# A change to a kernel

A Trainium2 kernel in raw Bass. Each change is traced through the code before it is run; then its result is given, and at the end why.

## The inputs

From the reference program:

~~~python
kernel_name = 'mk_macaron_d1_jaxref_r8_43d6f5'
~~~

The reference program's inputs, by name, type and shape:

~~~text
L0_attn_x: float32 [4, 1024, 256]
L0_attn_w_q: float32 [256, 256]
L0_attn_w_k: float32 [256, 256]
L0_attn_w_v: float32 [256, 256]
L0_attn_w_o: float32 [256, 256]
L0_attn_gate: float32 [1]
L0_attn_memories: float32 [4, 256, 256]
L0_attn_memory_norms: float32 [4, 256]
L0_ffn_w_gate: float32 [1024, 256]
L0_ffn_w_up: float32 [1024, 256]
L0_ffn_w_down: float32 [256, 1024]
~~~

## The kernel

This version passes the check below. Parts that the changes do not touch are left out, as marked.

~~~python
from contextlib import ExitStack
import concourse.bass as bass
from concourse import mybir
F32 = mybir.dt.float32
F32R = mybir.dt.float32r
BF16 = mybir.dt.bfloat16
ALU = mybir.AluOpType
ACT = mybir.ActivationFunctionType
AX = mybir.AxisListType
P = 128
B, S, D, F = 4, 1024, 256, 1024
HEADS, HD, MEM = 16, 16, 4
# ... lines 13 to 15 left out
CW = CT * P
CHUNKS = TILES // CT
DK = D // P
# ... lines 19 to 21 left out
GROUPS, GH = 4, 4
# ... lines 23 to 34 left out
    def __init__(self, sem, credit=0, step=1):
        self.sem, self.credit, self.step = sem, credit, step
    def after(self, i):
        return (i + (self.credit + 1)) * self.step
# ... lines 39 to 41 left out
def quads():
    out = []
    for qc, kbs in enumerate(((0, 1, 2, 3), (4, 0, 5, 1, 6, 2, 7, 3))):
        for kb in kbs:
            q0 = max(qc * CW, kb * P)
            out.append((qc, kb, (qc + 1) * CW - q0, kb >= qc * CT))
    return out
QUADS = quads()
NQ = len(QUADS)
FIRST_QUAD, LAST_QUAD = (0, CT), (CT - 1, NQ - 1)
DIAG = [sum(q[3] for q in QUADS[:i]) for i in range(NQ)]
# ... lines 53 to 67 left out
def masked_by_dve(G, u):
    in_front = G == 0 or G == 1 and u < NU0
# ... lines 70 to 78 left out
def timeline(next1, next2):
    walk1 = [(1, u) for u in range(NU0, NU)] * next1 + [(2, u) for u in range(NU0)] * next2
    walk2 = []
    for i in range(1, NQ + next1):
        walk2 += [("scores2", i, 0), ("scores2", i, 1), ("pv", i - 1)]
        if i == MAX0 and next1:
            walk2.append(("maxrows", 1, 0))
    walk2 += [("pv", NQ - 1)] * (not next1)
    if not next1:
        for phase, quad in enumerate(BEGIN):
            walk2.insert(walk2.index(("scores2", quad, 0)), ("begin", phase))
        walk2.insert(-1, ("begin", len(BEGIN)))
# ... lines 91 to 95 left out
    read, probs = [900, 1800], {0: 2500}
    while walk2 or units < len(walk1):
        ready = ring[-RING]
        if walk2:
# ... lines 100 to 102 left out
            elif step[0] == "pv":
                ready = max(probs[step[1]], o_free if step[1] in FIRST_QUAD else 0)
            elif step[0] == "begin":
                ready = t
            elif units < RING:
# ... lines 108 to 124 left out
        if step[0] == "scores2":
            _, _, w, diag = QUADS[step[1] % NQ]
# ... lines 127 to 133 left out
        elif step[0] == "pv":
            t += 4 * QUADS[step[1]][2] * PE_COL + 60
            if step[1] in LAST_QUAD:
                act = max(act, t + HOP) + CW * ACT_COL + ACT_STEP
                o_free = act + HOP
        elif step[0] == "begin":
# ... lines 140 to 168 left out
        for step, _, n in steps:
# ... lines 170 to 187 left out
def build(nc, x, wg, wu, wd, wq, wk, wv, wo, memT, norms, gate, out):
    ctx = ExitStack()
    with ctx:
        def sem(name):
            return ctx.enter_context(nc.semaphore(name))
        def sb(name, shape, dt=F32, where=ctx):
            return where.enter_context(nc.sbuf_tensor(name, shape, dt))
# ... lines 195 to 214 left out
        xT = pair("xT", [P, DK, CW])
# ... lines 216 to 257 left out
        with ExitStack() as r:
# ... lines 259 to 265 left out
            Osb = sb("Osb", [P, 2, CW], F32, r)
            den = sb("den", [P, HEADS * S // P], F32, r)
            with ExitStack() as f2:
                oT = pair("oT", [P, DK, CW], f2)
                o_in = sb("o_in", [P, 2, DK, CW], F32, f2)
                gated2 = sb("gated2", [P, 2, CW], F32, f2)
            slot(1)
            PT = sb("PT", [P, 2 * GH, CW], F32, r)
# ... lines 274 to 281 left out
        bank = [ctx.enter_context(nc.psum_tensor(f"bank{i}", [P, CW], F32)) for i in range(4)]
# ... lines 283 to 292 left out
        class Ln:
            def __init__(self, tag, xT):
                self.xT = xT
# ... lines 296 to 298 left out
                self.xn_done, self.xTr_done = sem("xn_done" + tag), sem("xTr_done" + tag)
                self.xh_done, self.xl_done = sem("xh_done" + tag), sem("xl_done" + tag)
        ln_f, ln_p = Ln("_f", xT), Ln("_p", xTp)
        class Ffn:
            def __init__(self, tag):
# ... lines 304 to 312 left out
                if self.second:
                    self.o_in = Tally(sem("o_in_done"), 0, 16)
                    self.o_div = Tally(sem("o_div"))
                    self.oh, self.ol = Tally(sem("oh")), Tally(sem("ol"))
# ... lines 317 to 321 left out
        ffn1, ffn2 = Ffn("1"), Ffn("2")
# ... lines 323 to 334 left out
        raw_ready, raw_step = Tally(sem("raw_ready")), sem("raw_step")
        rawT_done, raw_turned = Tally(sem("rawT_done")), Tally(sem("raw_turned"))
        rel_ready, rexp_done, rmax_done = Tally(sem("rel_ready")), Tally(sem("rexp_done")), Tally(sem("rmax_done"))
        am_ready, am_done = Tally(sem("am_ready")), Tally(sem("am_done"), 2)
        am_step = sem("am_step")
        scaled_done, sum_step, sum_done = Tally(sem("scaled_done")), sem("sum_step"), Tally(sem("sum_done"), 2)
        stack_in = [Tally(sem(f"stack_in{g}"), 0, 16 * 18) for g in range(GROUPS)]
        v_in = [Tally(sem(f"v_in{g}"), 0, 16) for g in range(GROUPS)]
        k_ones = [sem(f"k_ones{g}") for g in range(GROUPS)]
        ones_ok, ones_out = sem("ones_ok"), sem("ones_out")
        s_ready, ring_free = Tally(sem("s_ready")), Tally(sem("ring_free"))
        slots_ok, mx_done = sem("slots_ok"), Tally(sem("mx_done"))
        st_ready, p_done = Tally(sem("st_ready")), Tally(sem("p_done"), 2)
        masked, pv_done = Tally(sem("masked")), Tally(sem("pv_done"), 2)
        mT_ready = Tally(sem("mT_ready"), 1)
        mh_done = Tally(sem("mh_done"))
        neg_done, neg_rest = Tally(sem("neg_done")), sem("neg_rest")
        mm_done, ml_done = Tally(sem("mm_done")), Tally(sem("ml_done"))
        mrow_in = [Tally(sem(f"mrow_in{i}"), 1, 16 * 3) for i in range(2)]
        o_out = Tally(sem("o_out"), 1)
        O_out = [Tally(sem(f"O_out{qc}"), 1, 16) for qc in range(2)]
        def apart(eng):
            eng.nop(nofuse=True)
        def dve_stats(dve, ln, n, chunk):
            if not first(n):
                dve.wait_ge(ln.mv_done, n * CT)
                dve.wait_ge(ln.ve_done, n)
                apart(dve)
            for t in range(CT):
                if first(n) and t % 2 == 0:
                    dve.wait_ge(x0_in[t // 2], 16)
                dve.bn_stats(ln.stats[:, t, :], X[:, chunk * CT + t, :]).then_inc(ln.st_done, 1)
            for t in range(CT):
                dve.wait_ge(ln.st_done, n * CT + (t + 1))
                apart(dve)
                dve.bn_aggr(ln.mv[:, t, :], ln.stats[:, t, :]).then_inc(ln.mv_done, 1)
        def pool_rstd(pool, ln, n):
            pool.wait_ge(ln.mv_done, n * CT + CT)
            if not first(n):
                pool.wait_ge(ln.rs_done, n)
            apart(pool)
            pool.tensor_scalar(ln.veps[:, :], ln.mv[:, :, 1], LN_EPS, None, ALU.add).then_inc(ln.ve_done, 1)
            pool.wait_ge(ln.ve_done, n + 1)
            if not first(n):
                pool.wait_ge(ln.xn_done, n * CT)
            pool.tensor_tensor(ln.rstd[:, :], ln.veps[:, :], neg_half[:, :], ALU.pow).then_inc(ln.rs_done, 1)
        def dve_norm(dve, ln, n, chunk):
            dve.wait_ge(ln.rs_done, n + 1)
            if not first(n):
                dve.wait_ge(ln.xTr_done, n * DK)
            for t in range(CT):
                dve.tensor_scalar(xn[:, t, :], X[:, chunk * CT + t, :], ln.mv[:, t, 0:1], ln.rstd[:, t:t + 1],
                                  ALU.subtract, ALU.mult).then_inc(ln.xn_done, 1)
        def pe_xT(pe, ln, n, at):
            pe.wait_ge(ln.xn_done, n * CT + CT)
            if not first(n):
                pe.wait_ge(ln.xl_done, n * DK)
            for k in range(DK):
                for t in range(CT):
                    last = pe.transpose(at[k][:, t * P:(t + 1) * P], xn[:, t, k * P:(k + 1) * P], ident[:, :])
                last.then_inc(ln.xTr_done, 1)
        def pe_first_xT(pe):
            for _ in range(WARM):
                pe.matmul(bank[3][:, 0:P], ident[:, :], ident[:, :], start=True, stop=True)
            for t in range(CT):
                pe.wait_ge(ln_f.xn_done, t + 1)
                for k in range(DK):
                    last = pe.transpose(bank[k][:, t * P:(t + 1) * P], xn[:, t, k * P:(k + 1) * P], ident[:, :])
                    if t == CT - 1:
                        last.then_inc(ln_f.xTr_done, 1)
        def pe_first_up(pe):
            for w, dst, ready, free in ((wgs, half(0), ffn1.g_ready, ffn1.silu_done),
                                        (wus, half(2), ffn1.u_ready, ffn1.mul_done)):
                pe.wait_ge(free.sem, free.after(-2))
                for n, (a, b, k) in enumerate(((0, 0, 0), (1, 0, 0), (0, 0, 1), (1, 0, 1), (0, 1, 0), (0, 1, 1))):
                    pe.wait_ge(*((ln_f.xl_done, k + 1) if b else (ln_f.xh_done, k + 1)))
                    last = pe.matmul(dst, w[a][:, k, 0:P], xT[b][:, k, :], start=n == 0, stop=n == 2 * 3 - 1)
                last.then_inc(ready.sem, 1)
        def act_xT(act, ln, n, at):
# ... lines 414 to 419 stand in the diff
                dve.tensor_tensor(ln.xT[1][:, k, :], at[k][:, :], ln.xT[0][:, k, :].bitcast(F32),
                                  ALU.subtract).then_inc(ln.xl_done, 1)
        def products(pe, dst, w, x_, wi, xi, nk):
            n = 0
            for k in range(nk):
                for a, b in ((0, 0), (0, 1), (1, 0)):
                    last = pe.matmul(dst, wi(w[a], k), xi(x_[b], k), start=n == 0, stop=n == 3 * nk - 1)
                    n += 1
            return last
        def up_bank(f, c, j):
            if f.second and first(c) and j == 0:
                return bank[3][:, :], bank[0][:, :]
            return half(j % 2), half(2 + j % 2)
        def pe_up(pe, f, c, j):
            i = c * FK + j
            g_bank, u_bank = up_bank(f, c, j)
            for w, dst, ready, free in ((wgs, g_bank, f.g_ready, f.silu_done),
                                        (wus, u_bank, f.u_ready, f.mul_done)):
                pe.wait_ge(free.sem, free.after(i - 2))
                products(pe, dst, w, xT, lambda a, k: a[:, k, j * P:(j + 1) * P],
                         lambda a, k: a[:, k, :], DK).then_inc(ready.sem, 1)
        def pe_ffn_up(pe, f, c, more):
            for j in range(1 if first(c) else 0, FK):
                pe_up(pe, f, c, j)
        def pe_down(pe, f, c, t, dst):
            for j in range(FK):
                if t == 0:
                    pe.wait_ge(f.lo_done.sem, f.lo_done.after(c * FK + j))
                for n, (a, b) in enumerate(((0, 0), (0, 1), (1, 0))):
                    last = pe.matmul(dst, gT[a][:, j, t * P:(t + 1) * P], wds[b][:, j, :],
                                     start=j == 0 and n == 0, stop=j == FK - 1 and n == 2)
            last.then_inc(f.d_ready.sem, 1)
        def pe_ffn_down(pe, f, c, t):
            pe.wait_ge(f.x_done.sem, f.x_done.after(f.down_at(c) + t - 2))
            pe_down(pe, f, c, t, bank[2 + t % 2][:, 0:D])
        def proj_bank(c, t):
            return bank[(0 if t % 2 else 3) if first(c) else 2 + t % 2]
        def pe_proj(pe, f, c):
            for t in range(CT):
                dst = proj_bank(c, t)[:, 0:D]
                pe.wait_ge(f.x_done.sem, f.x_done.after(f.proj_at(c) + t - 2))
                pe.wait_ge(f.ol.sem, f.ol.after(c * DK + (DK - 1)))
                products(pe, dst, oT, wos, lambda a, k: a[:, k, t * P:(t + 1) * P],
                         lambda a, k: a[:, k, :], DK).then_inc(f.d_ready.sem, 1)
        def pe_ffn(pe, f, c, n_next):
            pe_ffn_up(pe, f, c, n_next is not None)
            if n_next is not None:
                pe_proj(pe, f, c + 1)
            for t in range(CT):
                if n_next is not None and t == CT - 1:
                    pe_xT(pe, ln_f, n_next, bank)
                pe_ffn_down(pe, f, c, t)
        def act_silu(act, f, c, j):
            i = c * FK + j
            act.wait_ge(f.g_ready.sem, f.g_ready.after(i))
            free = f.mul_done if f.second else f.lo_done
            act.wait_ge(free.sem, free.after(i - 2))
            act.activation(silu[:, j % 2, :], up_bank(f, c, j)[0], ACT.Silu).then_inc(f.silu_done.sem, 1)
        def act_hi(act, f, c, j):
            act.wait_ge(f.mul_done.sem, f.mul_done.after(c * FK + j))
            if j == 0:
                act.wait_ge(f.d_ready.sem, f.d_ready.after(c * 2 * CT + (CT - 1) if f.second else c * CT - 1))
            act.activation(gT[0][:, j, :], f.gated[:, j % 2, :], ACT.Copy).then_inc(f.hi_done.sem, 1)
        def act_ffn(act, f, c, n_next):
            for j in range(FK):
                act_silu(act, f, c, j)
                if j:
                    act_hi(act, f, c, j - 1)
                if n_next is not None and j == 4:
                    act_proj(act, f, c + 1)
            act_hi(act, f, c, FK - 1)
            if n_next is not None:
                act_xT(act, ln_f, n_next, bank)
        def act_proj(act, f, c):
            for k in range(DK):
                act.wait_ge(f.o_div.sem, f.o_div.after(c * DK + k))
                act.activation(oT[0][:, k, :], o_in[:, 0, k, :], ACT.Copy).then_inc(f.oh.sem, 1)
        def dve_proj_div(dve, f, c):
            dve.wait_ge(f.o_in.sem, f.o_in.after(c * 2 * HEADS + (2 * HEADS - 1)))
            for k in range(DK):
                dve.scalar_tensor_tensor(o_in[:, 0, k, :], o_in[:, 0, k, :], g_loc[:, 0:1], o_in[:, 1, k, :],
                                         ALU.mult, ALU.mult).then_inc(f.o_div.sem, 1)
# ... lines 502 to 504 left out
        def dve_proj_lo(dve, f, c):
            for k in range(DK):
                dve.wait_ge(f.oh.sem, f.oh.after(c * DK + k))
                dve.tensor_tensor(oT[1][:, k, :], o_in[:, 0, k, :], oT[0][:, k, :].bitcast(F32),
# ... lines 509 to 521 left out
        def dve_ffn(dve, f, c, n_next, next_chunk):
# ... lines 523 to 530 left out
            if n_next is not None:
                dve_residual(dve, f, next_chunk, f.proj_at(c + 1), 1.0)
                dve.wait_ge(f.x_done.sem, f.x_done.after(f.proj_at(c + 1) + (CT - 1)))
                dve_stats(dve, ln_f, n_next, next_chunk)
                dve_down(dve, f, c, (0, 1))
                dve_norm(dve, ln_f, n_next, next_chunk)
                dve_down(dve, f, c, (2,))
                dve_xT(dve, ln_f, n_next, bank)
# ... lines 539 to 541 left out
        def dve_down(dve, f, c, ts):
            for t in ts:
                i = f.down_at(c) + t
                dve.wait_ge(f.d_ready.sem, f.d_ready.after(i))
                dve.scalar_tensor_tensor(X[:, c * CT + t, :], bank[2 + t % 2][:, 0:D], 0.5,
# ... lines 547 to 551 left out
        def pool_ffn(pool, f, c, n_next):
            for j in range(FK):
                pool_lo(pool, f, c, j)
            if n_next is not None:
                pool_rstd(pool, ln_f, n_next)
        LAST = CHUNKS - 1
        tail_bank = [half(i) for i in range(4)]
        main_bank = [bank[i][:, :] for i in range(4)]
# ... lines 560 to 583 left out
        ring_at = [bank[0], bank[1], bank[3]]
# ... lines 585 to 593 left out
        def max_rows(eng, b, g, i):
            G = b * GROUPS + g
            for s, done in enumerate((mh_done, mm_done, ml_done)):
                eng.wait_ge(done.sem, done.after(2 * G + i))
# ... lines 598 to 602 left out
        def _(sp):
# ... lines 604 to 657 left out
            def load(b, g):
# ... lines 659 to 662 left out
                for i in range(6):
                    rows = slice(i * HD, (i + 1) * HD)
                    for qc in range(2):
                        sp.dma_start(Q[g][rows, qc, :, :], rows_of(q_parts, Q_ROWS[i], qc * CW, CW)).then_inc(done, 16)
# ... lines 667 to 687 left out
            for t in O_out:
                t.give(sp)
            def load_o(b, cc):
                sp.wait_ge(r_out.sem, r_out.after(b))
                for head in range(HEADS):
                    rows = slice(head % (HEADS // DK) * HD, (head % (HEADS // DK) + 1) * HD)
                    cols = slice(cc * CW, (cc + 1) * CW)
                    sp.dma_start(o_in[rows, 0, head // (HEADS // DK), :],
                                 o_dram[b, head // GH, head % GH, 0, :, cols]).then_inc(ffn2.o_in.sem, 16)
                    sp.dma_start(o_in[rows, 1, head // (HEADS // DK), :],
                                 r_dram[b, head, cols].partition_broadcast(HD)).then_inc(ffn2.o_in.sem, 16)
            def load_sums(b):
                for t in O_out:
# ... lines 701 to 710 left out
            def store_o(G, qc):
                sp.wait_ge(o_out.sem, o_out.after(2 * G + qc))
                sp.dma_start(o_dram[G // GROUPS, G % GROUPS, :, :, :, qc * CW:(qc + 1) * CW].rearrange(
                    "h r e q -> (h r e) q"), Osb[:, qc, :]).then_inc(O_out[qc].sem, 16)
            def core_turn(b, last=False):
                plan = turns(last)
                for g in range(GROUPS):
                    G = b * GROUPS + g
                    if G:
                        store_o(G - 1, 1)
                    if first(G):
                        max_rows(sp, *after_groups(b, g, 1), 0)
                    if not (last and g > 0):
                        if not first(G):
                            sp.wait_ge(pv_done.sem, pv_done.after(G * NQ - 1))
                        load(*after_groups(b, g, 3))
                    if not first(G) and not (last and g == GROUPS - 1):
# ... lines 728 to 732 left out
                    elif b and g == 1:
                        store_sums(b - 1)
                    store_o(G, 0)
                    if not (last and g == GROUPS - 1):
                        max_rows(sp, *after_groups(b, g, 1), 1)
                    else:
                        sp.wait_ge(ffn2.ol.sem, ffn2.ol.after(DK - 1))
# ... lines 740 to 750 left out
            def ffn2_pair(b, last=False):
                for cc in range(2):
                    c = b * 2 + cc
                    if not last:
                        sp.wait_ge(ffn2.ol.sem, ffn2.ol.after((c + 1) * DK + (DK - 1)))
# ... lines 756 to 759 left out
                    for t in range(0, CT, n):
                        tiles = slice(c * CT + t, c * CT + t + n)
                        sp.wait_ge(ffn2.x_done.sem, ffn2.x_done.after(ffn2.down_at(c) + t + n - 1))
                        sp.dma_start(out_v[:, tiles, :], X[:, tiles, :]).then_inc(ffn2.stored, 16)
            for b in range(B):
                ffn2_pair(b, b == B - 1)
            sp.wait_ge(ffn2.stored, 16 * (CHUNKS - 1 + CT))
        @block.gpsimd
        def _(pool):
# ... lines 769 to 777 left out
            pool_rstd(pool, ln_f, 0)
            for t in (ffn1.lo_done, ffn2.lo_done, pl_done, sl_done):
# ... lines 780 to 791 left out
            for c in range(CHUNKS):
# ... lines 793 to 795 left out
                for j in range(FK):
# ... lines 797 to 810 left out
                    if j == 2 and c < LAST:
                        pool_rstd(pool, ln_f, c + 1)
# ... lines 813 to 856 left out
            def causal(G, i, pair):
                if QUADS[i % NQ][3]:
                    pool.wait_ge(p_done.sem, p_done.after((G * NQ + i) * 2 + pair))
# ... lines 860 to 864 left out
            def core_turn(b, last=False):
                plan = turns(last)
                for g in range(GROUPS):
                    G = b * GROUPS + g
                    for step, a, n in plan[g]:
                        if step == "scores2":
                            causal(G, *a)
                        elif step == "maxrows":
                            row_parts(*after_groups(b, g, a[0]), a[1])
                        elif step == "begin" and a[0] == 2:
                            pool_rstd(pool, ln_f, CHUNKS)
# ... lines 876 to 898 left out
            for c in range(CHUNKS - 1):
                pool_ffn(pool, ffn2, c, c + (CHUNKS + 1))
            pool_ffn(pool, ffn2, CHUNKS - 1, None)
        @block.scalar
        def _(act):
            for t in (ffn1.silu_done, ffn2.silu_done):
# ... lines 905 to 978 left out
                act.activation(rawT_sb[:, :], raw_bank(k)[0:MEM, :], ACT.Copy,
                               accum_out=sums[:, k % 2:k % 2 + 1]).then_inc(rawT_done.sem, 1)
            def memory_softmax(b):
                act.wait_ge(rmax_done.sem, rmax_done.after(b))
                act.activation(rexp[:, :], rel[:, :], ACT.Exp, bias=rmax[:, 0:1],
                               accum_out=rsum[:, 0:1]).then_inc(rexp_done.sem, 1)
            up_part(0)
            act_xT(act, ln_f, 0, bank)
            for c in range(CHUNKS):
                k = c - 1
                for j in range(FK):
                    act_silu(act, ffn1, c, j)
                    if j:
                        act_hi(act, ffn1, c, j - 1)
                    if c == 0:
                        weights(j)
                    if k == 0 and j < CT:
                        memories_wo(j)
                    if k >= 0:
                        if j == 3:
                            act_xT(act, ln_p, k, xT_bank(k))
                        elif j == 4:
                            queries(k)
                        elif j == 5:
                            values(k, (0, 1))
                        elif j == 6:
                            values(k, (2, 3))
                            high(k, 2)
                            high(k, 3)
                act_hi(act, ffn1, c, FK - 1)
                if c < LAST:
                    act_xT(act, ln_f, c + 1, main_bank[0:2])
                if k >= 0:
                    norms_T(k)
                    middle(k, 2)
                    middle(k, 3)
                if c == 0:
                    act.activation(gate_e[:, :], gate_sb[:, :], ACT.Exp, scale=-1.0).then_inc(gate_step, 1)
                if k >= 0 and k % 2:
                    memory_softmax(k // 2)
            act_xT(act, ln_p, LAST, xT_bank(LAST))
            queries(LAST)
            values(LAST, range(CT))
            keys(LAST)
            norms_T(LAST)
            memory_softmax(B - 1)
            def memory_scale(t):
                act.wait_ge(am_ready.sem, am_ready.after(((B - 1) * BT + t) * 2 + 1))
                act.wait_ge(sum_done.sem, sum_done.after(t - 2))
                for m in (2, 3):
                    act.activation(scaled(t, m), mem_bank(B - 1, t)[1][:, m % 2 * D:(m % 2 + 1) * D], ACT.Copy,
                                   scale=coef[:, t, m:m + 1]).then_inc(scaled_done.sem, 1)
            act.wait_ge(ffn1.d_ready.sem, ffn1.d_ready.after(CHUNKS * CT - 1))
            act.wait_ge(raw_step, B * RAW)
            for t in range(BT):
                memory_scale(t)
            p_done.give(act)
            o_out.give(act)
            def negated_rows(b, g, i, n):
                m = 2 * (b * GROUPS + g) + i
                act.wait_ge(mT_ready.sem, mT_ready.after(m))
                act.wait_ge(ml_done.sem, ml_done.after(m - 2))
                act.activation(mx_rest[:, i, :], ring_at[ring_bank(n)][0:MX, 0:P], ACT.Copy,
                               scale=-1.0).then_inc(neg_done.sem, 1)
            def exps(G, i, pair):
                w = QUADS[i % NQ][2]
                if pair == 0:
                    act.wait_ge(pv_done.sem, pv_done.after(G * NQ + i - 2))
                act.wait_ge(st_ready.sem, st_ready.after((G * NQ + i) * 2 + pair))
                st = big[pair][:, :].rearrange("p (h q) -> p h q", h=2)
                h0 = (i % 2) * GH + 2 * pair
                act.activation(PT[:, h0:h0 + 2, 0:w], st[:, :, 0:w], ACT.Exp, scale=SCALE).then_inc(p_done.sem, 1)
            def core_turn(b, last=False):
                plan = turns(last)
                for g in range(GROUPS):
                    G = b * GROUPS + g
                    for step, a, n in plan[g]:
                        if step == "maxrows":
# ... lines 1057 to 1067 stand in the diff
                            act.activation(Osb[:, qc, :], bank[2][:, :], ACT.Copy).then_inc(o_out.sem, 1)
            act.wait_ge(sum_done.sem, sum_done.after(BT - 1))
            exps(0, 0, 0)
            exps(0, 0, 1)
            for b in range(B):
                core_turn(b, b == B - 1)
            act.preload_act_table(ACT.Silu)
            for c in range(CHUNKS - 1):
                act_ffn(act, ffn2, c, c + (CHUNKS + 1))
            act_ffn(act, ffn2, CHUNKS - 1, None)
        @block.vector
        def _(dve):
            for f in (ffn1, ffn2):
                f.mul_done.give(dve)
                f.x_done.give(dve)
            def up_part(i):
                cols = slice(i * UW, (i + 1) * UW)
                for n, (w, raw) in enumerate(((wgs, wg_raw), (wus, wu_raw))):
                    dve.wait_ge(up_hi, 2 * i + n + 1)
                    dve.tensor_tensor(w[1][:, :, cols], raw[:, :, cols], w[0][:, :, cols].bitcast(F32),
                                      ALU.subtract).then_inc(up_lo, 1)
            def weights(j):
                if j < UP - 1:
                    up_part(j + 1)
                if j == 3:
                    for i in range(2):
                        rows = slice(i * FK // 2, (i + 1) * FK // 2)
                        dve.wait_ge(wd_hi, i + 1)
                        dve.tensor_tensor(wds[1][:, rows, :], wd_raw[:, rows, :], wds[0][:, rows, :].bitcast(F32),
                                          ALU.subtract).then_inc(wd_lo, 1)
            def late_weights(t):
                if t < 2:
                    m = slice(t * MEM // 2, (t + 1) * MEM // 2)
                    dve.wait_ge(sp_hi, 2)
                    dve.tensor_tensor(memTs[1][:, m, :, :], memT_raw[:, m, :, :], memTs[0][:, m, :, :].bitcast(F32),
                                      ALU.subtract).then_inc(sp_lo, 1)
                if t == 1:
                    dve.tensor_tensor(wos[1][:, :, :], wqkvo_raw[:, 3, :, :], wos[0][:, :, :].bitcast(F32),
                                      ALU.subtract).then_inc(sp_lo, 1)
                for i in ((), (), (0, 1), (2,))[t]:
                    w = (wqs, wks, wvs)[i]
                    dve.wait_ge(sp_hi, 3 + i)
                    dve.tensor_tensor(w[1][:, :, :], wqkvo_raw[:, i, :, :], w[0][:, :, :].bitcast(F32),
                                      ALU.subtract).then_inc(sp_lo, 1)
                if t == 3:
                    dve.wait_ge(sp_hi, 6)
                    dve.tensor_tensor(nrm[1][:, :, :], nrm_raw[:, :, :], nrm[0][:, :, :].bitcast(F32),
                                      ALU.subtract).then_inc(sp_lo, 1)
            def memories_wo(j):
                for i in (2 * j, 2 * j + 1):
                    dve.wait_ge(mwo_hi, i + 1)
                    at = (slice(None), i // MEM, slice((i % MEM) * D, (i % MEM + 1) * D))
                    dve.tensor_tensor(mwo[1][at], main_bank[i % 2][:, 0:D], mwo[0][at].bitcast(F32),
                                      ALU.subtract).then_inc(mwo_lo.sem, 1)
            def gates():
                dve.wait_ge(gate_step, 1)
                dve.tensor_scalar(gate_d[:, :], gate_e[:, :], 1.0, None, ALU.add).then_inc(gate_step, 1)
                dve.wait_ge(gate_step, 2)
                dve.reciprocal(g_mem[:, :], gate_d[:, :]).then_inc(gate_step, 1)
                dve.wait_ge(gate_step, 3)
                dve.tensor_scalar(g_loc[:, :], g_mem[:, :], -1.0, 1.0, ALU.mult, ALU.add).then_inc(gate_step, 1)
                dve.wait_ge(gate_step, 4)
            for t in (mwo_lo, rest_done, sf_done, am_done):
                t.give(dve)
            def residual_stats(c, t):
                dve.wait_ge(ffn1.d_ready.sem, ffn1.d_ready.after(c * CT + t))
                tile = X[:, c * CT + t, :]
                dve.scalar_tensor_tensor(tile, down_bank(t), 0.5, tile, ALU.mult, ALU.add).then_inc(ffn1.x_done.sem, 1)
                if c and t == 0:
                    dve.wait_ge(ln_p.mv_done, c * CT)
                    dve.wait_ge(ln_p.ve_done, c)
                dve.wait_ge(ffn1.x_done.sem, ffn1.x_done.after(c * CT + t))
                dve.bn_stats(ln_p.stats[:, t, :], tile).then_inc(ln_p.st_done, 1)
                dve.wait_ge(ln_p.st_done, c * CT + t + 1)
                dve.bn_aggr(ln_p.mv[:, t, :], ln_p.stats[:, t, :]).then_inc(ln_p.mv_done, 1)
            def project_norm(k):
                if k < LAST:
                    dve.wait_ge(ln_f.xTr_done, (k + 2) * DK)
                dve_norm(dve, ln_p, k, k)
            def low(k, o):
                dve.wait_ge(ph_done.sem, ph_done.after(k * 4 + o))
                dve.wait_ge(pl_done.sem, pl_done.after(k * 4 + (o - 2)))
                dve.tensor_tensor(rest[:, o % 2, :], qk_bank(k, o), part[0][:, o % 2, :],
                                  ALU.subtract).then_inc(rest_done.sem, 1)
            def q_min(k, o):
                dve.wait_ge(ph_done.sem, ph_done.after(k * 4 + o))
                dve.wait_ge(sl_done.sem, sl_done.after(k * DK + (o - DK)))
                apart(dve)
# ... lines 1156 to 1223 left out
            dve_stats(dve, ln_f, 0, 0)
            dve_norm(dve, ln_f, 0, 0)
            up_part(0)
            dve_xT(dve, ln_f, 0, bank)
            for c in range(CHUNKS):
                k = c - 1
                for j in range(FK):
# ... lines 1231 to 1235 left out
                    if k >= 0 and j == 0:
                        if k % 2 == 0 and k:
                            memory_weights(k // 2 - 1)
                        project_norm(k)
                    if k >= 0 and j == 3:
                        dve_xT(dve, ln_p, k, xT_bank(k))
                    if c >= 3 and j < CT:
                        memory_add((c - 3) // 2, (c - 3) % 2 * CT + j)
                    if k >= 0 and j == 4:
                        queries(k)
                    if k == 0 and j < CT:
                        memories_wo(j)
                    if j == 2 and c < LAST:
                        dve.wait_ge(*(x1_in, 16) if c == 0 else (xr_in, 16 * (CHUNKS - 2)))
                        dve_stats(dve, ln_f, c + 1, c + 1)
                    if j == 5 and c < LAST:
                        if k >= 0:
                            dve.wait_ge(ln_p.xTr_done, (k + 1) * DK)
                        dve_norm(dve, ln_f, c + 1, c + 1)
                    if k >= 0 and j == 6:
                        low(k, 2)
                        low(k, 3)
                dve.wait_ge(ffn1.hi_done.sem, ffn1.hi_done.after(c * FK + FK - 1))
                dve.tensor_tensor(gT[1][:, FK - 1, :], ffn1.gated[:, (FK - 1) % 2, :], gT[0][:, FK - 1, :].bitcast(F32),
                                  ALU.subtract).then_inc(last_lo, 1)
                if c < LAST:
                    dve_xT(dve, ln_f, c + 1, main_bank[0:2])
                for t in range(CT):
                    if k >= 0 and k % 2 and t == 1:
                        raw_sums(k)
                    residual_stats(c, t)
                    if c == 0:
                        late_weights(t)
                    if k >= 0 and t == 1:
                        raw_clip(k)
                    if k >= 0 and k % 2 and t == 2:
                        relevance(k // 2)
            def row_max(b, g, u, n, done):
                G = b * GROUPS + g
                qt, h, nh, _, _, slot = UNITS[u]
                s = ring_at[ring_bank(n)][:, :].rearrange("p (h k) -> p h k", h=nh)
                col = qt // CT * MX + h * CT + qt % CT
                dve.wait_ge(s_ready.sem, s_ready.after(G * NU + u))
                if masked_by_dve(G, u):
                    for j in range(GH):
                        last = dve.tensor_tensor_reduce(s[:, j, :], s[:, j, :], mask_f[:, :], 1.0, -3.0e38,
                                                        ALU.add, ALU.max,
                                                        part_mx[:, g % 2, col + j * CT:col + j * CT + 1, slot])
                    last.then_inc(ring_free.sem, 1)
                else:
                    dve.tensor_reduce(part_mx[:, g % 2, col:col + (nh - 1) * CT + 1:CT, slot], s, AX.X,
                                      ALU.max).then_inc(ring_free.sem, 1)
                if u in (NU0 - 1, NU - 1):
                    i = int(u == NU - 1)
                    dve.wait_ge(*done)
                    if not first(G) and not first(G - 1):
                        dve.wait_ge(mT_ready.sem, mT_ready.after(2 * (G - 2) + i))
                    cols = slice(i * MX, (i + 1) * MX)
                    dve.tensor_reduce(rmx[:, g % 2, cols], part_mx[:, g % 2, cols, :], AX.X,
                                      ALU.max).then_inc(mx_done.sem, 1)
            def core_maxrows(b, g, i, n):
                m = 2 * (b * GROUPS + g) + i
                s = ring_at[ring_bank(n)][0:MX, 0:P]
                dve.wait_ge(mrow_in[i].sem, mrow_in[i].after(b * GROUPS + (g - 1)))
                dve.wait_ge(mT_ready.sem, mT_ready.after(m))
                apart(dve)
                dve.tensor_scalar(mx_part[0][:, i, :], s, -1.0, None, ALU.mult).then_inc(mh_done.sem, 1)
                dve.wait_ge(mh_done.sem, mh_done.after(m))
                dve.scalar_tensor_tensor(mx_rest[:, i, :], s, -1.0, mx_part[0][:, i, :], ALU.mult,
                                         ALU.subtract).then_inc(ring_free.sem, 1)
            def core_turn(b, last=False):
                plan = turns(last)
                for g in range(GROUPS):
                    if b and g == 1:
                        dve_sums(dve, b - 1)
                    for step, a, n in plan[g]:
                        if step == "scores1":
                            row_max(*after_groups(b, g, a[0]), a[1], n, ring_done(b, n))
# ... lines 1314 to 1328 stand in the diff
                        row_max(0, *a, n, ring_done(0, n))
                    else:
                        core_maxrows(0, *a, n)
            dve.wait_ge(ffn1.d_ready.sem, ffn1.d_ready.after(CHUNKS * CT - 1))
            dve.memset(part_mx[:, :, :, :], -3.0e38).then_inc(slots_ok, 1)
            dve.wait_ge(slots_ok, 1)
            project_norm(LAST)
            memory_add(B - 2, CT)
            memory_add(B - 2, CT + 1)
            dve_xT(dve, ln_p, LAST, xT_bank(LAST))
            memory_add(B - 2, CT + 2)
            queries(LAST)
            start(START[:EARLY])
            memory_add(B - 2, CT + 3)
            start(START[EARLY:2 * EARLY])
            low(LAST, 2)
            low(LAST, 3)
            start(START[2 * EARLY:3 * EARLY])
            raw_sums(LAST)
            raw_clip(LAST)
            relevance(B - 1)
            start(START[3 * EARLY:4 * EARLY])
            memory_weights(B - 1)
            for t in range(BT):
                memory_add_half(t)
                start(beside_half(t, 0))
                start(beside_half(t, 1))
            start(REST)
            dve.wait_ge(mask_f_ok, 2)
            for b in range(B):
                core_turn(b, b == B - 1)
            for c in range(CHUNKS - 1):
                dve_ffn(dve, ffn2, c, c + (CHUNKS + 1), c + 1)
            dve_ffn(dve, ffn2, CHUNKS - 1, None, None)
        @block.tensor
        def _(pe):
            pe.wait_ge(consts, 4)
            for f in (ffn1, ffn2):
                f.d_ready.give(pe)
            def weights(j):
                if j % (FK // UP) == 0:
                    pe.wait_ge(up_lo, 2 * (j // (FK // UP)) + 2)
            def memories_wo(j):
                pe.wait_ge(sp_lo, 3)
                for i in (2 * j, 2 * j + 1):
                    dk, m = i // MEM, i % MEM
                    pe.wait_ge(mwo_lo.sem, mwo_lo.after(i - 2))
                    products(pe, main_bank[i % 2][:, 0:D], memTs, wos,
                             lambda a, k: a[:, m, k, dk * P:(dk + 1) * P],
                             lambda a, k: a[:, k, :], DK).then_inc(mwo_ready.sem, 1)
            def project(k, o):
                w = wqs if o < DK else wks
                products(pe, qk_bank(k, o), w, xTp, lambda a, kk: a[:, kk, (o % DK) * P:(o % DK + 1) * P],
                         lambda a, kk: a[:, kk, :], DK).then_inc(qk_ready.sem, 1)
            def queries(k):
                pe.wait_ge(ln_p.xl_done, (k + 1) * DK)
                project(k, 0)
                project(k, 1)
            def keys(k):
                project(k, 2)
                project(k, 3)
            def values(k):
                for t in range(CT):
                    if k == LAST and t == 2:
                        pe.wait_ge(rest_done.sem, rest_done.after(k * 4))
                        pe.wait_ge(sf_done.sem, sf_done.after(k * DK))
                    products(pe, v_bank(k, t), xTp, wvs, lambda a, kk: a[:, kk, t * P:(t + 1) * P],
                             lambda a, kk: a[:, kk, :], DK).then_inc(v_ready.sem, 1)
            def norms_T(k):
                if k < LAST:
                    pe.wait_ge(rest_done.sem, rest_done.after(k * 4 + 2))
                pe.wait_ge(sl_done.sem, sl_done.after(k * DK + 1))
                products(pe, raw_bank(k)[0:MEM, :], nrm, sig, lambda a, kk: a[:, kk, :],
                         lambda a, kk: a[:, kk, k % 2 * CW:(k % 2 + 1) * CW], DK).then_inc(raw_ready.sem, 1)
            def norms_turned(k):
                pe.wait_ge(rawT_done.sem, rawT_done.after(k))
                apart(pe)
                for t in range(CT):
# ... lines 1407 to 1424 left out
            for c in range(CHUNKS):
                k = c - 1
                if c:
                    pe.wait_ge(ln_f.xl_done, (c + 1) * DK)
                mb, m0 = (c - 3) // 2, (c - 3) % 2 * CT
                for j in range(FK):
# ... lines 1431 to 1442 left out
                    if c >= 3:
                        if j == 0:
                            memory_tile(mb, m0)
                        elif j == 1:
                            memory_tile(mb, m0 + 1)
                        elif j == 2:
                            added(mb, m0)
                            memory_tile(mb, m0 + 2)
                        elif j == 3:
# ... lines 1452 to 1475 left out
                if c < LAST:
                    pe_xT(pe, ln_f, c + 1, main_bank[0:2])
                if k >= 0:
                    norms_T(k)
                for t in range(CT):
                    if t >= 2:
                        pe.wait_ge(ffn1.x_done.sem, ffn1.x_done.after(c * CT + t - 2))
                    elif k >= 0:
# ... lines 1484 to 1486 left out
                    if k >= 0 and t == 1:
                        if c < LAST:
                            pe.wait_ge(ln_f.xl_done, (c + 2) * DK)
# ... lines 1490 to 1492 left out
            def tail(start):
# ... lines 1494 to 1521 left out
                for t in range(BT):
                    if t == 1:
                        pe.wait_ge(raw_step, B * RAW - 3)
                    elif t > 1:
# ... lines 1526 to 1532 left out
            pv_done.give(pe)
# ... lines 1534 to 1552 left out
            def scores2(b, g, i, pair):
                n = ((b * GROUPS + g) * NQ + i) * 2 + pair
                b, g = after_groups(b, g, i // NQ)
                qc, kb, w, _ = QUADS[i % NQ]
                G = b * GROUPS + g
                if i % NQ == 0 and pair == 0:
                    pe.wait_ge(k_ones[g], 16)
                if i % NQ in FIRST_QUAD and pair == 0:
                    pe.wait_ge(mrow_in[qc].sem, mrow_in[qc].after(G))
                pe.wait_ge(p_done.sem, p_done.after(n - 2))
                for j in range(2):
                    h = 2 * pair + j
                    last = pe.matmul(big[pair][:, j * CW:j * CW + w], K[g][0:ROWS, h, kb * P:(kb + 1) * P],
                                     Q[g][0:ROWS, qc, h, CW - w:CW], start=True, stop=True)
                last.then_inc(st_ready.sem, 1)
            def pv(b, g, i):
                qc, kb, w, diag = QUADS[i]
                G = b * GROUPS + g
                if i == 0:
                    pe.wait_ge(v_in[g].sem, v_in[g].after(b))
                if i in FIRST_QUAD:
                    pe.wait_ge(o_out.sem, o_out.after(2 * G + qc - 1))
                if diag:
                    pe.wait_ge(masked.sem, masked.after((G * NDIAG + DIAG[i]) * 2 + 1))
                else:
                    pe.wait_ge(p_done.sem, p_done.after((G * NQ + i) * 2 + 1))
                for h in range(GH):
                    last = pe.matmul(bank[2][h * VW:(h + 1) * VW, CW - w:CW], Vg[g][:, kb, h * VW:(h + 1) * VW],
                                     PT[:, (i % 2) * GH + h, 0:w], start=i in FIRST_QUAD, stop=i in LAST_QUAD)
                last.then_inc(pv_done.sem, 1)
# ... lines 1583 to 1585 left out
            def core_turn(b, last=False):
                plan = turns(last)
                for g in range(GROUPS):
                    for step, a, n in plan[g]:
# ... lines 1590 to 1592 left out
                        elif step == "scores2":
                            scores2(b, g, *a)
                        elif step == "pv":
                            pv(b, g, a[0])
                        elif step == "maxrows":
                            s = next_bank(b, n)
                            core_maxrows(*after_groups(b, g, a[0]), a[1], s)
                        elif step == "begin":
                            if a[0] == 1:
                                pe.wait_ge(*ring_done(b, count(plan) - 1))
                                pe_proj(pe, ffn2, 0)
                            elif a[0] == 3:
                                pe_xT(pe, ln_f, CHUNKS, bank)
                            elif a[0] == 4:
                                pe.wait_ge(ln_f.xl_done, (CHUNKS + 1) * DK)
                                pe_up(pe, ffn2, 0, 0)
# ... lines 1609 to 1623 left out
            pe.wait_ge(p_done.sem, p_done.after(2 * B * GROUPS * NQ - 1))
            pe.wait_ge(o_out.sem, o_out.after(2 * B * GROUPS - 1))
            for c in range(CHUNKS - 1):
                pe.wait_ge(ln_f.xl_done, c * DK + (CHUNKS + 1) * DK)
                pe_ffn(pe, ffn2, c, c + (CHUNKS + 1))
            pe.wait_ge(ln_f.xl_done, 2 * CHUNKS * DK)
            pe_ffn(pe, ffn2, CHUNKS - 1, None)
# ... lines 1631 to 1640 left out
    data = dict(
        x=np.asarray(L0_attn_x).reshape(TOK, D),
        wg=by_partition(np.asarray(L0_ffn_w_gate).T), wu=by_partition(np.asarray(L0_ffn_w_up).T),
        wd=by_partition(np.asarray(L0_ffn_w_down).T),
        wq=by_partition(np.asarray(L0_attn_w_q).T), wk=by_partition(np.asarray(L0_attn_w_k).T),
        wv=by_partition(np.asarray(L0_attn_w_v).T), wo=by_partition(np.asarray(L0_attn_w_o).T),
# ... lines 1647 to 1660 left out
~~~

## The check

Each version is built for the chip and then run in the instruction-level simulator with its race detector on. The run must end, and the outputs must be finite and agree with the reference within bounds. A version can fail by a data race, a semaphore race, a deadlock, NaN or inf, wrong values, a read of memory that it has not written, or a refusal by the build. The simulator fills memory that was never written with NaN and refuses most reads of bytes that still belong to an earlier tile.

## Change 1, to the kernel above

~~~diff
--- before.py
+++ after.py
@@ -414,6 +414,8 @@
             for k in range(DK):
                 act.wait_ge(ln.xTr_done, n * DK + (k + 1))
                 act.activation(ln.xT[0][:, k, :], at[k][:, :], ACT.Copy).then_inc(ln.xh_done, 1)
+        def dve_evicts(G):
+            return G == B * GROUPS - 1
         def dve_xT(dve, ln, n, at):
             for k in range(DK):
                 dve.wait_ge(ln.xh_done, n * DK + (k + 1))
@@ -1057,11 +1059,7 @@
                             negated_rows(*after_groups(b, g, a[0]), a[1], n)
                         elif step == "scores2":
                             exps(G, *a)
-                        elif step == "begin" and a[0] == 0:
-                            act_proj(act, ffn2, 0)
-                        elif step == "begin" and a[0] == 3:
-                            act_xT(act, ln_f, CHUNKS, bank)
-                        elif step == "pv" and a[0] in LAST_QUAD:
+                        elif step == "pv" and a[0] in LAST_QUAD and not dve_evicts(G):
                             qc = LAST_QUAD.index(a[0])
                             act.wait_ge(pv_done.sem, pv_done.after(G * NQ + a[0]))
                             act.wait_ge(O_out[qc].sem, O_out[qc].after(G - 1))
@@ -1314,15 +1312,27 @@
                         elif step == "begin":
                             if a[0] == 0:
                                 dve_proj_div(dve, ffn2, 0)
+                                for k in range(DK):
+                                    dve.wait_ge(ffn2.o_div.sem, ffn2.o_div.after(k))
+                                    dve.tensor_copy(oT[0][:, k, :], o_in[:, 0, k, :]).then_inc(ffn2.oh.sem, 1)
                                 dve_proj_lo(dve, ffn2, 0)
                             elif a[0] == 1:
                                 dve.wait_ge(sum_done.sem, sum_done.after(BT - 1))
                                 dve_residual(dve, ffn2, 0, 0, 1.0)
                                 dve.wait_ge(ffn2.x_done.sem, ffn2.x_done.after(CT - 1))
                                 dve_stats(dve, ln_f, CHUNKS, 0)
+                            elif a[0] == 2:
                                 dve_norm(dve, ln_f, CHUNKS, 0)
                             elif a[0] == 3:
+                                for k in range(DK):
+                                    dve.wait_ge(ln_f.xTr_done, CHUNKS * DK + (k + 1))
+                                    dve.tensor_copy(xT[0][:, k, :], bank[k][:, :]).then_inc(ln_f.xh_done, 1)
                                 dve_xT(dve, ln_f, CHUNKS, bank)
+                        elif step == "pv" and a[0] in LAST_QUAD and dve_evicts(b * GROUPS + g):
+                            G, qc = b * GROUPS + g, LAST_QUAD.index(a[0])
+                            dve.wait_ge(pv_done.sem, pv_done.after(G * NQ + a[0]))
+                            dve.wait_ge(O_out[qc].sem, O_out[qc].after(G - 1))
+                            dve.tensor_copy(Osb[:, qc, :], bank[2][:, :]).then_inc(o_out.sem, 1)
             def start(steps):
                 for step, a, n in steps:
                     if step == "scores1":
~~~

### Trace

1. The hunks, in order.
 - A new helper `dve_evicts(G)` is true only for G = B*GROUPS-1 = 15.
 - On ACT, the `begin` 0 branch (`act_proj`: oT[0], `oh`), the `begin` 3 branch (`act_xT`: xT[0], banks 0/1, `xh_done`) and the `Osb` copy for G = 15 (bank[2], `o_out`) are gone.
 - On DVE, `begin` 0 gains two copies o_in to oT[0] with `oh`; `dve_norm` moves from phase 1 to phase 2; `begin` 3 gains two copies bank[k] to xT[0] with `xh_done`; a `pv` branch copies bank[2] into `Osb`, incrementing `o_out`.

2. Names and operands. `dve_evicts` sits in `build`, ahead of the engine blocks, and both closures see it. `tensor_copy` on DVE reads PSUM or SBUF and writes SBUF, which is legal: the Trainium skill's PSUM page gives VectorE a PSUM read. Shapes: oT[0][:, k, :], o_in[:, 0, k, :], xT[0][:, k, :] and bank[k] are all [128, 512]. DVE already writes oT[1] and xT[1], the other halves of the same pairs, so their dtype is an existing DVE output. Its value is the same copy as ACT.Copy, and the low part is computed from whatever was stored.

3. Phase 0. `dve_proj_div` increments `o_div` per k, and each copy waits `o_div.after(k)` = k+1, so 1 and 2. The copy increments `oh`, and `dve_proj_lo` waits `oh.after(k)` = 1 and 2. Same-engine RAW is therefore held by semaphores, as the skill's VectorE page demands. PE `pe_proj` waits `ol.after(1)`; `ol` comes from subtracts issued after the `oh` waits, so both oT halves have landed.

4. Is `oh` now raised by two engines without order? ACT's next increments are for chunk 1, after `o_div.after(2)` = 3. DVE reaches that third `o_div` only after its own `oh` waits of 1 and 2 in phase 0. The order is DVE 1, 2, then ACT 3, 4. The same chain orders the write of oT[0] by ACT after the DVE write.

5. oT shares space with slot 1, by the closed `f2` stack. Are PE's reads of group 13 finished before DVE writes oT[0]? DVE has waited on `s_ready` for G = 15 units, issued by PE in later turns, and matmuls complete in program order. DVE also wrote oT[1] at this point before. The o_in load also follows SP's `store_o(13, 1)` and its `o_out` wait. No gap is visible.

6. Phase 3. PE increments `xTr_done` to 17 and 18 (n = 8, DK = 2); the DVE copies wait `CHUNKS * DK + (k + 1)` = 17, 18. Each increments `xh_done`, and `dve_xT` waits 17, 18. While k = 0 is copied from bank 0, PE may still write bank 1, a different bank. PE phase 4 writes banks 3 and 0 only after `xl_done` ≥ 18, raised by DVE subtracts behind both copies. Older readers of xT[0], the ffn1 matmuls, ended before DVE passed `ffn1.d_ready.after(CHUNKS * CT - 1)`.

7. `xh_done` with two writers: ACT's 15th and 16th increments were awaited by DVE in the ffn1 `dve_xT`. ACT's 19th follows `xTr_done` 19, and PE's next transpose waits `xl_done` ≥ 18, hence after both DVE increments. Ordered on each side.

8. `o_out` (credit 1, after(i) = i+2). ACT covers indices 0 to 29. DVE gives 30 and 31, so the total is 33, matching PE's final `o_out.after(31)` = 33. Can DVE's increment overtake ACT's index 29? DVE waits `pv_done.after(15*12+3)`, and PE's pv(0) of G = 15 waits `o_out.after(29)` = 31, which is ACT's last. Then pv(4) waits `o_out.after(30)` = 32, which only DVE supplies. No wait can be met by two alternatives.

9. Osb and bank[2]. DVE waits `O_out[qc].after(14)` = 256: 16 from `give` plus 15 stores of 16. That orders the write after both the last DMA read and ACT's earlier write. The bank[2] read is behind `pv_done`, and the next PE write to that bank is behind `o_out`, so no bank conflict opens. VW rows and both 512-column passes fill the bank: quads 0 and 4 have w = 512.

10. Deadlock. DVE now sits in the chain pv(3), DVE copy, pv(4). PE, ACT, DVE and Pool walk the same plan. Was there a DVE wait on something later in the plan? `dve_norm` in phase 1 waits `rs_done`, which Pool raises in phase 2 after its earlier `causal` calls. With evictions on DVE that could close a ring if pv(3) lay between the phases. The diff moves `dve_norm` to phase 2, the step where `pool_rstd` runs, so the look-ahead is gone. PE's transposes are in phase 3, later.

11. Phase 0 waits on the load of o_in. That SP call is in lines left out, yet the last turn's printed order is `store_o(G, 0)` immediately followed by the `ffn2.ol.after(DK - 1)` wait, and `ol` needs the load. The load is therefore issued before `store_o(15, 0)` and cannot depend on DVE's eviction. Phase 1 exchanges d_ready and x_done with `pe_proj` in the same step: tiles 0 and 1 need only credits, tile 2 needs DVE's first residual.

12. Last trips: DVE phase 3, then phase 4 (PE `pe_up`, needing `xl_done` 18), then pv(11), then DVE's copy at `pv_done` 194. SP's store of (15, 1) follows index 31. PE's phase 4 waits only on credits for `silu_done` and `mul_done`. No engine waits backwards.

13. Waits that left ACT: `o_div`, `xTr_done`, `pv_done` and `O_out` for G = 15. ACT can now do `act_silu(0, 0)` while pv(11) runs. It waits `g_ready`, reads bank[3], and writes silu[:, 0, :]. If silu shared bytes with PT that would race, but its allocation is left out; it serves ffn1 and ffn2 alike, and no printed line puts it in the attention region. `act_hi` writes gT only after `mul_done` from `dve_ffn`, behind DVE's evictions. `act_silu(0, 1)` needs PE past its final `o_out` wait.

14. Weighing. No printed line leaves an access unordered or a count short. The riskiest new access is DVE's copy of bank[2] to `Osb` amid the begin phases. `pv_done`, `O_out[qc].after(G - 1)` and PE's `o_out.after(2 * G + qc - 1)` close its data side, and the shift of `dve_norm` to phase 2 closes the ring. The remaining doubt is the unseen placement of silu and of `BEGIN`. The forecast is a pass.

Verdict before the run: it passes the check (chance of passing: 87 in 100).

### Result

The version read memory that it had not written, or went out of bounds.

~~~text
RuntimeError: Attempt to read data for sbuf tensor PT (id: 94) accessed memory that's potentially conflicting with
  - silu (line 194, 
~~~

## Trying a fix

Step 13 named this fault only as a condition and set it aside. The cut message confirms its condition: `PT` (id 94) and `silu` (`line 194`, `sb`) share bytes. The conflicting read is likely `pv(11)` of G = 15. ACT lost its wait for `pv_done` 194 and needs it back before `act_silu(0, 0)`.

~~~diff
--- before.py
+++ after.py
@@ -1071,4 +1071,5 @@
                 core_turn(b, b == B - 1)
             act.preload_act_table(ACT.Silu)
+            act.wait_ge(pv_done.sem, pv_done.after(B * GROUPS * NQ - 1))
             for c in range(CHUNKS - 1):
                 act_ffn(act, ffn2, c, c + (CHUNKS + 1))
~~~

The wait `pv_done.after(191)` is 194, the last count PE raises, so every read of `PT` precedes the first `silu` write of `ffn2`. PE reaches it with the eviction of quad 3 and all `exps` done and needs nothing from `act_silu`, so no ring forms. Evictions stay on DVE, and no count changes. The remaining risk is another left-out overlap that ACT's removed waits had covered; later ACT writes follow `g_ready` or `mul_done`. Chance of passing: 90 in 100.

The patched version passed the check.

The pass confirms that ACT's missing wait was the fault. Step 13 did not find it, as said above: it named the fault as a condition and set it aside. The cut message does not name the reader; that it is `pv(11)` is inferred from the code, in which `pe_up` of phase 4, and with it `g_ready`, comes after `pv(10)` and before `pv(11)`. The patched version was not run on a chip. The line cures the fault: `silu[:, 0, :]` is now written only after the last `pv`. Every move to DVE stays. The wait only keeps `act_silu(0, 0)` from starting before `pv(11)` is done, an order that the code before the change also kept; the table preload still stands ahead of the wait. The printed code shows no second place to mend.

## Why change 1 failed

The message supplies the shared bytes, and the code supplies the missing order. Before the change ACT evicted the last quad itself, and `act.wait_ge(pv_done.sem, pv_done.after(G * NQ + a[0]))` in its own queue protected `silu`. `g_ready` cannot replace it: `walk2.insert(-1, ("begin", len(BEGIN)))` puts `pe_up` before the final `pv`. A chip is likely harmed too: engines synchronise only through semaphores, so SiLU values could replace probabilities still to be multiplied.

The trace in hindsight. Step 13 went wrong in its weighing. It listed the lost `pv_done` wait and said that an overlap with PT "would race". It then set that aside with "no printed line puts it in the attention region", taking absence of a line as safety. Printed lines pointed the other way: `PT` is allocated inside `with ExitStack() as r:`, and the nested `f2` stack frees `oT` and `o_in` before `slot(1)` and `PT` are allocated, so this kernel lets tensors share bytes. The overlap itself is not printed, but the loss of order is.

Step 12 said no engine waits backwards, which answers deadlock only. Step 14 repeated the doubt about silu and still forecast a pass. Its claim that no printed line leaves an access unordered is false for ACT's `silu` write against the last `pv`, and it named DVE's copy of bank[2] as the riskiest access instead. Step 8 holds: its counts of 32 and 33 are right.

To carry over. When an instruction moves to another engine, list each wait that leaves the old queue and check which later reads and writes of that queue the wait had ordered, including those of tensors whose allocation scopes let them share bytes. Each one that shares bytes with an access the lost wait had covered, where at least one of the two is a write, and that nothing else orders, needs a wait ahead of it again, or separate bytes.
